# A change to a kernel

A Trainium2 kernel in raw Bass. Each change is traced through the code before it is run; then its result is given, and at the end why.

## The inputs

From the reference program:

~~~python
kernel_name = 'mk_flamingo_gated_d1_seqx_r8_9ce867'
~~~

The reference program's inputs, by name, type and shape:

~~~text
x: float32 [16, 64, 128]
ctx_1024: float32 [16, 64, 128]
mask_BxS2_bf0: bool [16, 64]
g_xattn: float32 [1]
g_ffn: float32 [1]
L0_xattn_Wq: float32 [128, 128]
L0_xattn_bq: float32 [128]
L0_xattn_Wkv: float32 [128, 256]
L0_xattn_bkv: float32 [256]
L0_xattn_Wout: float32 [128, 128]
L0_xattn_bout: float32 [128]
L0_ffn_router_w: float32 [128, 8]
L0_ffn_router_b: float32 [8]
L0_ffn_w_c_fc: float32 [8, 128, 512]
L0_ffn_b_c_fc: float32 [8, 1, 512]
L0_ffn_w_gate: float32 [8, 128, 512]
L0_ffn_b_gate: float32 [8, 1, 512]
L0_ffn_w_c_proj: float32 [8, 512, 128]
L0_ffn_b_c_proj: float32 [8, 1, 128]
~~~

## The kernel

This version passes the check below. Parts that the changes do not touch are left out, as marked.

~~~python
from contextlib import ExitStack
# ... lines 2 to 7 stand in the diff
ALU = mybir.AluOpType
ACT = mybir.ActivationFunctionType
AX_X = mybir.AxisListType.X
EPS = 1e-5
MASKED = -1.0e30
LOAD_FACTOR = 1.2
TOP_K = 2
def gated_attention_moe(nc, x, ctx_in, mask, g_xattn, g_ffn, wq, bq, wkv, bkv, wout, bout,
                        router_w, router_b, w_fc, b_fc, w_gate, b_gate, w_proj, b_proj, out):
    B, T, C = x.shape
    E = router_w.shape[1]
    F = w_fc.shape[2]
    H = 16
    D = C // H
    CAP = int(LOAD_FACTOR * TOP_K * T // E)
    P = 2 * T
    NP = B // 2
    HALF = C // 2
    HH = H // 2
    FC = F // 128
    SLOTS = 2 * CAP
    PS = E * SLOTS
    ES = B * CAP
    GROUPS = [(0, 3), (3, 3), (6, 2)]
    GW = 3 * SLOTS
    SCALE = float(D) ** -0.5
    assert P == 128 and C == 128 and D == 8 and NP == 8 and E == 8
    with ExitStack() as stack:
        def sb(name, shape, dt=F32):
            return stack.enter_context(nc.sbuf_tensor(name, shape, dt))
        def ps(name, shape):
# ... lines 39 to 49 stand in the diff
        b_rows = sb("b_rows", [77, 128])
        bT = sb("bT", [128, 77])
        bq_sb, bk_sb, bv_sb = bT[:, 72:74], bT[:, 74:76], bT[:, 76:77]
        bout_bc = sb("bout_bc", [P, C])
# ... lines 54 to 59 left out
        rw_sb = sb("rw_sb", [C, E])
        rb_bc = sb("rb_bc", [P, E])
        mask_nat = sb("mask_nat", [P, NP, T], U8)
        mask_u8 = sb("mask_u8", [64, NP, T], U8)
        penalty = sb("penalty", [64, NP, T], BF16)
        batch_row = sb("batch_row", [64, P], BF16)
        nmask = sb("nmask", [P, NP])
# ... lines 67 to 76 stand in the diff
        ident = sb("ident", [128, 128])
        hmask = sb("hmask", [P, HH])
        before = sb("before", [P, P], BF16)
        same = sb("same", [P, P], BF16)
        iota_e = sb("iota_e", [P, E])
        iota_s = sb("iota_s", [P, CAP])
# ... lines 83 to 85 left out
        veps = sb("veps", [P, NP])
        rstd = sb("rstd", [P, NP])
        stats2 = sb("stats2", [P, NP, 6])
# ... lines 89 to 108 stand in the diff
        lg = sb("lg", [P, NP, E])
        mx = sb("mx", [P, NP, 8])
        ix = sb("ix", [P, NP, 8], U32)
# ... lines 112 to 116 left out
        slotc = sb("slotc", [P, NP, E])
        dl = sb("dl", [P, NP])
        ex = sb("ex", [P, NP])
        den = sb("den", [P, NP])
        pr = sb("pr", [P, 2, NP])
# ... lines 122 to 137 stand in the diff
        p6 = ps("p6", [128, 512])
        p7 = ps("p7", [128, 512])
        OS_PS = [pT2[:, 512:1024]] * 5 + [pS[0][:, 0:512]]
        LATE = 4
        DVE_NORM = 5
        BANKS = [pS[0][:, 0:512], pS[0][:, 512:1024], pS[1][:, 0:512], pS[1][:, 512:1024]]
        X2T_PS = [p6[:, 2 * P:3 * P]] * LATE + [BANKS[p % 2][:, 0:P] for p in range(LATE, NP)]
        LG_PS = [(p7[:, C + p * E:C + (p + 1) * E] if p < LATE else BANKS[2][:, (p - LATE) * E:(p - LATE + 1) * E])
                 for p in range(NP)]
        O_PS = [p6[:, 0:2 * P]] * (NP - 1) + [BANKS[3][:, 0:2 * P]]
# ... lines 148 to 154 stand in the diff
        ld_wkv = sem("ld_wkv")
        ld_bias = sem("ld_bias")
        ld_gate = sem("ld_gate")
# ... lines 158 to 162 left out
        ld_exp = [sem(f"ld_exp{e}") for e in range(E)]
# ... lines 164 to 192 left out
        s_ps = sem("s_ps")
# ... lines 194 to 198 left out
        nan_ready = sem("nan_ready")
        lg_read = sem("lg_read")
        x2_stats = sem("x2_stats")
# ... lines 202 to 207 stand in the diff
        aT_ready = sem("aT_ready")
        y_ps = sem("y_ps")
        x2_ready = sem("x2_ready")
        xb_ready = sem("xb_ready")
        tg_ready = sem("tg_ready")
        xn2_ready = sem("xn2_ready")
        rstd2_late = sem("rstd2_late")
        xn2_late = sem("xn2_late")
# ... lines 216 to 223 left out
        slot_ready = sem("slot_ready")
        coll_ready = sem("coll_ready")
        xe_ps = sem("xe_ps")
        hg_ps = sem("hg_ps")
        h_ready = sem("h_ready")
        u_ready = sem("u_ready")
        z_ready = sem("z_ready")
# ... lines 231 to 236 left out
        yf_ps = sem("yf_ps")
        fin_ready = sem("fin_ready")
        x_v = x.rearrange("(n a) i c -> (a i) n c", a=2)
# ... lines 240 to 245 stand in the diff
            return v.rearrange("(o c) -> o c", o=1)
        def link(eng, chain, count, ins):
# ... lines 248 to 250 left out
        block = stack.enter_context(nc.Block())
        @block.sync
        def _(sp):
            for h in range(2):
                sp.dma_start(x_sb[:, h * XH:(h + 1) * XH, :], x_v[:, h * XH:(h + 1) * XH, :]).then_inc(ld_x[h], 16)
            sp.dma_start(b_rows[0:32, :], b_fc.rearrange("e o (c p) -> (e o c) p", p=128)).then_inc(ld_bias, 16)
            sp.dma_start(b_rows[32:64, :], b_gate.rearrange("e o (c p) -> (e o c) p", p=128)).then_inc(ld_bias, 16)
            sp.dma_start(b_rows[64:72, :], b_proj.rearrange("e o c -> (e o) c")).then_inc(ld_bias, 16)
            for at, vec in ((72, bq), (74, bkv[0:C])):
                sp.dma_start(b_rows[at:at + 2, :].rearrange("f (a r) -> f a r", a=2),
                             vec.rearrange("(f a r) -> f a r", f=2, a=1).broadcast_to([2, 2, HALF])
                             ).then_inc(ld_bias, 16)
            sp.dma_start(b_rows[76:77, :], row(bkv[C:2 * C])).then_inc(ld_bias, 16)
            for a in range(2):
                sp.dma_start(mask_nat[64 * a:64 * a + 64, :, :],
                              mask.rearrange("(o n a) j -> o a n j", a=2, o=1)[:, a].broadcast_to([64, NP, T])
                              ).then_inc(ld_mask, 16)
                sp.dma_start(mask_u8[32 * a:32 * a + 1, :, :],
                              mask.rearrange("(o n a) j -> o a n j", a=2, o=1)[:, a]).then_inc(ld_mask, 16)
            sp.dma_start(wout_sb[:, :], wout).then_inc(ld_wout, 16)
            sp.dma_start(bout_bc[:, :], row(bout).broadcast_to([P, C])).then_inc(ld_gate, 16)
            sp.dma_start(gx[:, :], row(g_xattn).broadcast_to([P, 1])).then_inc(ld_gate, 16)
            sp.dma_start(gf[:, :], row(g_ffn).broadcast_to([P, 1])).then_inc(ld_gate, 16)
# ... lines 274 to 282 stand in the diff
            sp.wait_ge(st_out, 32)
        @block.gpsimd
        def _(pool):
# ... lines 286 to 293 left out
            for a in range(2):
                part = hmask[64 * a:64 * a + 64, :]
                then(g.affine_select(out=part, in_=part, compare_op=ALU.is_ge, fill=0.0, base=0,
                                     pattern=[[-D, HH]], channel_multiplier=1))
                then(g.affine_select(out=part, in_=part, compare_op=ALU.is_ge, fill=0.0, base=D - 1,
                                     pattern=[[D, HH]], channel_multiplier=-1))
            g.memset(mhalf[:, :], -0.5).then_inc(c_head, 1)
            g.memset(vbd[:, 0:B * HH * 16], 0.0).then_inc(c_zero, 1)
            for h in range(2):
                lo, hi = h * XH, (h + 1) * XH
# ... lines 304 to 306 left out
            g.memset(vbd[:, B * HH * 16:], 0.0).then_inc(c_zero, 1)
            then(g.memset(batch_row[:, :], 0.0))
            g.memset(batch_row[0:1, 0:T], 1.0).then_inc(c_pair, 1)
            pool.wait_ge(c_pair, 1)
            g.memset(batch_row[32:33, T:P], 1.0).then_inc(c_pair, 1)
# ... lines 312 to 322 left out
            then(g.tensor_tensor(xt[:, :, :], x_sb[:, :, :], nanfix[:, :].unsqueeze(2).broadcast_to([P, NP, C]),
# ... lines 324 to 327 left out
            g.memset(before[0:T, T:P], 0.0).then_inc(c_route, 1)
            pool.wait_ge(c_route, 1)
            then(g.memset(same[:, :], 1.0))
            g.memset(same[0:T, T:P], 0.0).then_inc(c_route, 1)
            pool.wait_ge(c_route, 2)
            g.memset(same[T:P, 0:T], 0.0).then_inc(c_route, 1)
# ... lines 334 to 336 left out
            g.iota(iota_s[:, :], [[1, CAP]], base=1, channel_multiplier=0,
                   allow_small_or_imprecise_dtypes=True).then_inc(c_route, 1)
            pool.wait_ge(bias_y_ready, 1)
            pool.wait_ge(tg_ready, 1)
# ... lines 341 to 348 stand in the diff
                power = g.tensor_tensor(rstd2[:, p:p + 1], veps2[:, p:p + 1], mhalf[:, p:p + 1], ALU.pow)
                if p < DVE_NORM:
                    then(power)
                    g.tensor_scalar(xn2[:, p, :], x2[:, p, :], mv2[:, p, 0:1], rstd2[:, p:p + 1],
# ... lines 353 to 365 stand in the diff
            def keep_busy(bank, times):
                for _ in range(times):
                    mm(bank[:, 0:128], ident[:, :], ident[:, :], start=True, stop=True)
            pe.wait_ge(c_ident, 1)
            keep_busy(BANKS[1], 7)
            for h in range(2):
                pe.wait_ge(ld_ctx[h], 16)
                for j in range(XH):
                    last = nc.tensor.transpose(pT2[:, 512 * h + 128 * j:512 * h + 128 * j + 128],
                                               c_sb[:, h * XH + j, :], ident[:, :])
                last.then_inc(cT_ps, 1)
                keep_busy(BANKS[1], 2)
            pe.wait_ge(cT_ready, 2)
            pe.wait_ge(ld_wkv, 16)
            cTv = cT[:, :].rearrange("c (n a j) -> c a n j", a=2, j=T)
            for f in range(2):
                for a in range(2):
                    last = mm(BANKS[2 + f][64 * a:64 * a + 64, :], wkv_sb[:, HALF * f:HALF * f + HALF],
                              cTv[:, a], start=True, stop=True, tile_position=(0, 64 * a))
                last.then_inc(k_ps, 1)
            pe.wait_ge(ld_bias, 16 * 6)
            nc.tensor.transpose(BANKS[0][:, 0:77], b_rows[:, :], ident[0:77, 0:77]).then_inc(bT_ps, 1)
            for h in range(2):
                pe.wait_ge(xn_ready, h + 1)
                for j in range(XH):
                    last = nc.tensor.transpose(pT2[:, 512 * h + 128 * j:512 * h + 128 * j + 128],
                                               xn[:, h * XH + j, :], ident[:, :])
                last.then_inc(xT_ps, 1)
# ... lines 394 to 397 left out
            for f in range(2):
                for a in range(2):
                    last = mm((p6, p7)[f][64 * a:64 * a + 64, :], wq_sb[:, HALF * f:HALF * f + HALF],
                              xTv[:, a], start=True, stop=True, tile_position=(0, 64 * a))
                last.then_inc(q_ps, 1)
            kv = kbd[:, :, :].rearrange("p h (f n j) -> p f n h j", f=2, n=NP)
            def scores(p, f):
# ... lines 405 to 414 left out
                last = mm(bank, qbd[:, f, p, :, :].rearrange("p a i -> p (a i)"), kv[:, f, p],
                          start=False, stop=True)
                if f == 1:
                    last.then_inc(s_ps, 1)
            def transpose_probs(p):
                pe.wait_ge(exped, p + 1)
                for h in range(2):
# ... lines 422 to 425 left out
                    for m in range(4 * h, 4 * h + 4):
                        last = nc.tensor.transpose(
                            pT2[:, 128 * m:128 * m + 128],
                            pm[:, p % 2, 2 * m:2 * m + 2, :].rearrange("p h j -> p (h j)"), ident[:, :])
                    last.then_inc(pT_ps, 1)
            def weighted_values(p):
# ... lines 432 to 438 left out
                for a in range(2):
                    for q in range(2):
                        for r in range(4):
                            at = (2 * p + a) * 256 + 64 * r + 32 * q
                            m = 2 * r + q
                            last = mm(O_PS[p][32 * r:32 * r + 32, a * T:(a + 1) * T], vbd[:, at:at + 32],
                                      pT[:, p % 2, m * 128 + a * T:m * 128 + (a + 1) * T],
                                      start=(q == 0), stop=(q == 1), tile_position=(0, 32 * r))
                for q in range(2):
                    for r in range(4):
                        m = 2 * r + q
                        last = mm(O_PS[p][32 * r:32 * r + 32, P:2 * P], ones_q[:, q, :],
                                  pT[:, p % 2, m * 128:m * 128 + 128],
                                  start=(q == 0), stop=(q == 1), tile_position=(0, 32 * r))
                last.then_inc(o_ps, 1)
            def turn_x2(p):
                if p < LATE:
                    pe.wait_ge(aT_ready, p + 3)
                    pe.wait_ge(xn2_ready, p + 1)
                else:
                    if p >= LATE + 2:
                        pe.wait_ge(x2T_ready, p - 1)
                    if p < DVE_NORM:
                        pe.wait_ge(xn2_ready, p + 1)
                    else:
                        pe.wait_ge(xn2_late, p + 1 - DVE_NORM)
                nc.tensor.transpose(X2T_PS[p], xn2[:, p, :], ident[:, :]).then_inc(x2T_ps, 1)
            def logits(p):
                pe.wait_ge(x2T_ready, p + 1)
                pe.wait_ge(x2_ready, p + 3 if p < LATE else NP)
                mm(LG_PS[p], xn2T[:, p, :], rw_sb[:, :], start=True, stop=True).then_inc(lg_ps, 1)
            def project(p):
# ... lines 471 to 475 left out
                mm(Y_PS[p], aT[:, p % 2, :], wout_sb[:, :], start=True, stop=True).then_inc(y_ps, 1)
            def values(t):
                for b in range(8 * t, 8 * t + 8):
                    for s in range(2):
                        last = mm(pT2[64 * s:64 * s + 64, b * 64:b * 64 + 64],
                                  cT[:, b * T:(b + 1) * T], wv[:, s], start=True, stop=True,
                                  tile_position=(0, 64 * s))
                last.then_inc(v_ps, 1)
            wv = wkv_sb[:, C:2 * C].rearrange("c (m s d) -> c s m d", s=2, d=D)
# ... lines 485 to 500 left out
            mm(p7[:, 0:C], bvm[:, :], wout_sb[:, :], start=True, stop=True).then_inc(bvy_ps, 1)
            pe.wait_ge(c_quarter, 4)
            pe.wait_ge(ld_router, 32)
            for p in range(NP + 1):
                if p >= NP - 1:
                    pe.wait_ge(shifted, NP - 1)
                    keep_busy(BANKS[1], 2)
                if 1 <= p < NP - 1:
# ... lines 509 to 514 stand in the diff
                    logits(p - 6)
                if p >= 3:
# ... lines 517 to 524 stand in the diff
                    weighted_values(p - 2)
            logits(3)
            weighted_values(NP - 1)
            keep_busy(IDLE, 2)
            project(NP - 2)
            turn_x2(4)
            keep_busy(IDLE, 2)
            project(NP - 1)
            def counts(g):
                pe.wait_ge(oh_ready, 2 * g + 2)
                pe.wait_ge(c_route, 5)
                first, second = (oh[:, k, g * XH:(g + 1) * XH, :].rearrange("p n e -> p (n e)") for k in range(2))
                w = XH * E
                mm(COUNT_PS[g][:, 0:w], before[:, :], first, start=True, stop=True)
                mm(COUNT_PS[g][:, w:2 * w], before[:, :], second, start=True, stop=False)
# ... lines 540 to 548 stand in the diff
            turn_x2(6)
            keep_busy(IDLE, 2)
            turn_x2(7)
            keep_busy(IDLE, 2)
            for p in range(LATE, NP):
                logits(p)
            for n in range(XH - 1):
# ... lines 556 to 584 stand in the diff
                gr, h = divmod(i, 2)
                e0, ne = GROUPS[gr]
                w = ne * SLOTS
                if i >= 1:
                    pe.wait_ge(collT_ready, i)
                for j in range(4):
                    last = nc.tensor.transpose(pT2[0:w, 512 + 128 * j:512 + 128 * j + 128],
                                               coll[:, 4 * h + j, e0 * SLOTS:e0 * SLOTS + w], ident[:, :])
                last.then_inc(cT2_ps, 1)
            def turn_out(i):
                gr, h = divmod(i, 2)
                e0, ne = GROUPS[gr]
                w = ne * SLOTS
                pe.wait_ge(collT_ready, 6)
                if 1 <= i < 5:
                    pe.wait_ge(os_ready, i)
                pe.wait_ge(oT_ready, e0 + ne)
                for j in range(4):
                    last = nc.tensor.transpose(OS_PS[i][0:w, 128 * j:128 * j + 128],
                                               oT[:, gr, 4 * h + j, 0:w], ident[:, :])
                last.then_inc(os_ps, 1)
            def collect(i):
                gr, h = divmod(i, 2)
                w = GROUPS[gr][1] * SLOTS
                pe.wait_ge(os_ready, i + 1)
                for j in range(4):
                    last = mm((p6, p7)[h][:, 128 * j:128 * j + 128], collT[0:w, gr, 4 * h + j, :],
                              osl[0:w, i % 2, j, :], start=(gr == 0 and j == 0), stop=(gr == 2),
# ... lines 613 to 628 stand in the diff
            pe.wait_ge(u_ready, E * FC)
            turn_out(5)
            collect(4)
            collect(5)
        @block.scalar
        def _(act):
            sc = nc.scalar
            for h in range(2):
                act.dma_start(c_sb[:, h * XH:(h + 1) * XH, :], c_v[:, h * XH:(h + 1) * XH, :]).then_inc(ld_ctx[h], 16)
# ... lines 638 to 640 left out
            sc.activation(warm[:, :], ident[:, 0:1], ACT.Exp)
            for h in range(2):
                act.wait_ge(cT_ps, h + 1)
                sc.activation(cT[:, 512 * h:512 * h + 512], pT2[:, 512 * h:512 * h + 512], ACT.Copy
                              ).then_inc(cT_ready, 1)
            act.wait_ge(bT_ps, 1)
            sc.activation(bT[:, :], BANKS[0][:, 0:77], ACT.Copy).then_inc(bT_ready, 1)
            act.wait_ge(bT_ready, 1)
            act.wait_ge(k_ps, 1)
            sc.activation(ks[:, 0:512], BANKS[2], ACT.Identity, bias=bk_sb[:, 0:1]).then_inc(k_ready, 1)
            act.wait_ge(xT_ps, 2)
            sc.activation(xnT[:, 512:1024], pT2[:, 512:1024], ACT.Copy).then_inc(xT_ready, 1)
            act.wait_ge(c_head, 1)
            act.wait_ge(k_ready, 2)
            for h in range(5, 8):
                sc.activation(kbd_v[:, h, :, 0, :], ks_v[:, :, 0, :], ACT.Copy, scale=hmask[:, h:h + 1]
# ... lines 657 to 660 left out
            for h in range(2):
                for a in range(2):
                    q = slice(64 * a, 64 * a + 64)
                    sc.activation(qbd[q, 1, h * XH:h * XH + XH, a, :],
                                  p7[q, 256 * h:256 * h + 256].rearrange("p (n i) -> p n i", n=XH),
                                  ACT.Identity, bias=bqs[q, 1:2], scale=SCALE).then_inc(qbd_ready_act, 1)
            act.wait_ge(c_zero, 2)
            for t in range(2):
                act.wait_ge(v_ps, t + 1)
                src = pT2[:, 512 * t:512 * t + 512].rearrange("p (x q d) -> p x q d", q=2, d=D)
                dst = vbd[:, 2048 * t:2048 * t + 2048].rearrange("p (x w) -> p x w", w=64)
                for s in range(2):
                    for q in range(2):
                        at = 48 * q + 8 * s
                        sc.activation(dst[64 * s:64 * s + 64, :, at:at + 8], src[64 * s:64 * s + 64, :, q, :],
                                      ACT.Copy).then_inc(v_ready, 1)
            def later_keys(h):
                sc.activation(kbd_v[:, h, :, 1, :], ks_v[:, :, 1, :], ACT.Copy, scale=hmask[:, h:h + 1]
                              ).then_inc(kbd_ready_act, 1)
            act.wait_ge(ld_gate, 48)
            sc.activation(tgx[:, :], gx[:, :], ACT.Tanh).then_inc(tg_ready, 1)
            sc.activation(tgf[:, :], gf[:, :], ACT.Tanh).then_inc(tg_ready, 1)
            def exps(p):
                act.wait_ge(shifted, p + 1)
                sc.activation(pm[:, p % 2, :, :], pm[:, p % 2, :, :], ACT.Exp).then_inc(exped, 1)
            def x2T_out(p):
                act.wait_ge(x2T_ps, p + 1)
                sc.activation(xn2T[:, p, :], X2T_PS[p], ACT.Copy).then_inc(x2T_ready, 1)
            def probs_out(p):
                if p >= 2:
                    act.wait_ge(o_ps, p - 1)
                for h in range(2):
# ... lines 693 to 720 stand in the diff
                if m >= 2:
                    act.wait_ge(u_ready, m - 1)
                sc.activation(hs[:, m % 2, :], pS[m % 2][:, 0:ES], ACT.Identity,
                              bias=bfc_sb[:, e, c:c + 1]).then_inc(h_ready, 1)
            def silu(m):
                act.wait_ge(u_ready, m + 1)
                sc.activation(z[:, m % 3, :], hg[:, m % 2, :], ACT.Silu).then_inc(z_ready, 1)
            def expert_out(e):
                gr = min(e // 3, 2)
                k = e - GROUPS[gr][0]
                act.wait_ge(f_ps, e + 1)
                sc.activation(oT[:, gr, :, k * SLOTS:(k + 1) * SLOTS],
# ... lines 733 to 740 stand in the diff
                if 1 <= m <= M:
                    silu(m - 1)
        @block.vector
        def _(dve):
# ... lines 745 to 753 left out
            v.memset(qbd[:, :, :, :, :], 0.0).then_inc(qbd_zero, 1)
            for h in range(2):
                dve.wait_ge(ld_x[h], 16)
                for k in range(h * XH, (h + 1) * XH):
                    v.bn_stats(stats[:, k, :], x_sb[:, k, :]).then_inc(dve_chain, 1)
                n[0] += XH
                dve.wait_ge(dve_chain, n[0])
                for k in range(h * XH, (h + 1) * XH):
                    last = v.bn_aggr(mv[:, k, :], stats[:, k, :])
                    if k < (h + 1) * XH - 1:
                        last.then_inc(dve_chain, 1)
                        n[0] += 1
                last.then_inc(var_ready, 1)
            for h in range(2):
                dve.wait_ge(rstd_ready, h + 1)
                for k in range(h * XH, (h + 1) * XH):
                    last = v.tensor_scalar(xn[:, k, :], x_sb[:, k, :], mv[:, k, 0:1], rstd[:, k:k + 1],
                                           ALU.subtract, ALU.mult)
                last.then_inc(xn_ready, 1)
# ... lines 773 to 775 left out
            v.tensor_scalar(ks[:, 512:1024], BANKS[3], bk_sb[:, 1:2], None, ALU.add).then_inc(k_ready, 1)
            dve.wait_ge(xT_ps, 1)
            v.tensor_copy(xnT[:, 0:512], pT2[:, 0:512]).then_inc(xT_ready, 1)
# ... lines 779 to 795 left out
            v.tensor_copy(bvm[:, :], bv_sb.broadcast_to([C, P])).then_inc(bvm_ready, 1)
# ... lines 797 to 800 left out
            v.tensor_tensor(nanfix[:, :], nmask[:, :], nmask[:, :], ALU.subtract).then_inc(nan_ready, 1)
            def shift(p):
                dve.wait_ge(s_ps, p + 1)
# ... lines 804 to 815 left out
            def normalise_late(p):
                dve.wait_ge(rstd2_late, p + 1 - DVE_NORM)
                v.tensor_scalar(xn2[:, p, :], x2[:, p, :], mv2[:, p, 0:1], rstd2[:, p:p + 1],
                                ALU.subtract, ALU.mult).then_inc(xn2_late, 1)
            def best(g):
                pairs = range(g * XH, (g + 1) * XH)
                both = slice(g * XH, (g + 1) * XH)
                dve.wait_ge(ld_router, 32)
                dve.wait_ge(lg_ps, (g + 1) * XH)
                src = p7[:, C:C + XH * E] if g == 0 else BANKS[2][:, 0:XH * E]
                v.tensor_tensor(lg[:, both, :], src.rearrange("p (n e) -> p n e", e=E),
                                rb_bc[:, :].unsqueeze(1).broadcast_to([P, XH, E]), ALU.add).then_inc(lg_read, 1)
# ... lines 828 to 844 left out
            for p in range(NP + 1):
                if p < NP:
                    shift(p)
                if p == 1:
                    dve.wait_ge(bvy_ps, 1)
                    dve.wait_ge(ld_gate, 48)
                    v.tensor_tensor(bias_y[:, :], p7[:, 0:C], bout_bc[:, :], ALU.add).then_inc(bias_y_ready, 1)
# ... lines 852 to 857 left out
            def choices(g):
                pairs = slice(g * XH, (g + 1) * XH)
# ... lines 860 to 866 left out
            def places(g):
                pairs = slice(g * XH, (g + 1) * XH)
                w = XH * E
                dve.wait_ge(pos_ps, g + 1)
                dve.wait_ge(oh_ready, 2 * g + 2)
                for k, pos in ((0, pos0), (1, pos1)):
                    v.scalar_tensor_tensor(out=pos[:, pairs, :].rearrange("p n e -> p (n e)"),
                                           in0=COUNT_PS[g][:, k * w:(k + 1) * w], scalar=1.0,
                                           in1=oh[:, k, pairs, :].rearrange("p n e -> p (n e)"),
# ... lines 876 to 878 left out
                then(v.tensor_tensor(slot[:, pairs, :], pos0[:, pairs, :], pos1[:, pairs, :], ALU.add))
            def dispatching(lo, hi, a):
                q = slice(64 * a, 64 * a + 64)
                dvw = disp[q, lo:hi, :].rearrange("p n (e a s) -> p (n e) a s", a=2, s=CAP)
                v.tensor_tensor(dvw[:, :, a, :],
                                slot[q, lo:hi, :].rearrange("p n e -> p (n e)").unsqueeze(2)
                                .broadcast_to([T, (hi - lo) * E, CAP]),
                                iota_s[q, :].unsqueeze(1).broadcast_to([T, (hi - lo) * E, CAP]), ALU.is_equal
# ... lines 887 to 890 left out
            choices(0)
            residual(NP - 1)
# ... lines 893 to 899 stand in the diff
            choices(1)
            v.tensor_tensor(dl[:, :], mx[:, :, 1], mx[:, :, 0], ALU.subtract).then_inc(dl_ready, 1)
            places(1)
# ... lines 903 to 911 stand in the diff
                dve.wait_ge(h_ready, m + 1)
                if m >= 2:
                    dve.wait_ge(z_ready, m - 1)
# ... lines 915 to 920 stand in the diff
                dve.wait_ge(cT2_ps, i + 1)
                v.tensor_copy(collT[0:w, gr, 4 * h:4 * h + 4, :].rearrange("s n t -> s (n t)"),
                              pT2[0:w, 512:1024]).then_inc(collT_ready, 1)
            def slots_out(i):
                gr, h = divmod(i, 2)
                w = GROUPS[gr][1] * SLOTS
# ... lines 927 to 929 left out
                v.tensor_copy(osl[0:w, i % 2, :, :].rearrange("s n c -> s (n c)"),
                              OS_PS[i][0:w, :]).then_inc(os_ready, 1)
            def weights():
# ... lines 933 to 936 left out
                for k, w in ((0, pw0), (1, pw1)):
                    v.tensor_tensor(w[:, :, :], oh[:, k, :, :],
                                    pr[:, k, :].unsqueeze(2).broadcast_to([P, NP, E]), ALU.mult
                                    ).then_inc(dve_chain, 1)
                v.tensor_scalar(slotc[:, :, :], slot[:, :, :], float(CAP), None, ALU.min).then_inc(dve_chain, 1)
# ... lines 942 to 963 stand in the diff
            slots_out(4)
            slots_out(5)
            for h in range(2):
                dve.wait_ge(yf_ps, 5 + h)
                v.scalar_tensor_tensor(out=fin[:, 4 * h:4 * h + 4, :].rearrange("p n c -> p (n c)"),
                                       in0=(p6, p7)[h][:, :], scalar=tgf[:, 0:1],
# ... lines 970 to 976 left out
def kernel(**inputs):
# ... lines 978 to 983 left out
    for name in _INS:
        a = _np.ascontiguousarray(inputs[name])
        arrays[f"in_{name}_dram"] = a
        args.append(nc.dram_tensor(f"in_{name}_dram", a.shape, _mybir.dt.from_np(a.dtype), kind="ExternalInput").ap())
    for i, (shape, dtype) in enumerate(_OUTS):
        dt = _mybir.dt.from_np(_np.dtype(dtype))
        args.append(nc.dram_tensor(f"out_{i}_dram", shape, dt, kind="ExternalOutput").ap())
# ... lines 991 to 994 left out
~~~

## The check

Each version is built for the chip and then run in the instruction-level simulator with its race detector on. The run must end, and the outputs must be finite and agree with the reference within bounds. A version can fail by a data race, a semaphore race, a deadlock, NaN or inf, wrong values, a read of memory that it has not written, or a refusal by the build. The simulator fills memory that was never written with NaN and refuses most reads of bytes that still belong to an earlier tile. The race detector takes semaphore waits and drains, with what follows from them, as order. Queue order serves between TensorE's matmuls and transposes, except in the row-tile case below; on another engine it does not order a compute instruction's write after an earlier compute instruction's read, whatever the distance. It also counts as data races, when nothing orders them, two engines on one PSUM bank and 32-partition quadrant, reads included; two matmuls from different row tiles of one tiling mode into one bank and quadrant; and two Pool instructions in which different Q7 cores both read or both write the same 16 partitions, the cores being counted from each operand's start partition. A wait on an engine's compute instruction covers its earlier compute instructions. Most reads of SBUF or PSUM bytes last written under another tensor's name are refused, padding included.

## Change 1, to the kernel above

~~~diff
--- before.py
+++ after.py
@@ -2,6 +2,7 @@
 import concourse.bass as bass
 from concourse import mybir
 F32 = mybir.dt.float32
+F32R = mybir.dt.float32r
 BF16 = mybir.dt.bfloat16
 U8 = mybir.dt.uint8
 U32 = mybir.dt.uint32
@@ -39,11 +40,9 @@
             return stack.enter_context(nc.psum_tensor(name, shape, F32))
         def sem(name):
             return stack.enter_context(nc.semaphore(name))
-        x_sb = sb("x_sb", [P, NP, C])
         c_sb = sb("c_sb", [P, NP, C])
         xn = sb("xn", [P, NP, C])
         xnT = sb("xnT", [C, NP * P])
-        cT = sb("cT", [C, NP * P])
         wq_sb = sb("wq_sb", [C, C])
         wkv_sb = sb("wkv_sb", [C, 2 * C])
         wout_sb = sb("wout_sb", [C, C])
@@ -67,10 +66,10 @@
         live = sb("live", [P, NP])
         rlive = sb("rlive", [P, NP])
         nanfix = sb("nanfix", [P, NP])
-        xt = sb("xt", [P, NP, C])
-        wfc_sb = sb("wfc_sb", [C, E, F])
-        wg_sb = sb("wg_sb", [C, E, F])
-        wp_sb = sb("wp_sb", [128, E, FC, C])
+        w_hi_first = sb("w_hi_first", [128, E // 2, 3, F], F32R)
+        with nc.sbuf_tensor("w_raw", [128, E, 3, F], F32) as w_raw:
+            pass
+        w_lo = sb("w_lo", [128, E, 3, F], F32R)
         bfc_sb = bT[:, 0:E * FC].rearrange("p (e c) -> p e c", e=E)
         bg_sb = bT[:, E * FC:2 * E * FC].rearrange("p (e c) -> p e c", e=E)
         bp_sb = bT[:, 2 * E * FC:2 * E * FC + E]
@@ -89,20 +88,13 @@
         mv2 = sb("mv2", [P, NP, 2])
         veps2 = sb("veps2", [P, NP])
         rstd2 = sb("rstd2", [P, NP])
-        ks = sb("ks", [P, 2 * NP * T])
-        kbd = sb("kbd", [P, HH, 2 * NP * T])
-        qbd = sb("qbd", [P, 2, NP, 2, T])
-        vbd = sb("vbd", [P, B * HH * 32])
-        pm = sb("pm", [P, 2, H, T])
         negmax = sb("negmax", [P, NP, H])
         ones_q = sb("ones_q", [P, 2, 32])
         rden = sb("rden", [C, 2, P])
         bvm = sb("bvm", [C, P])
         bias_y = sb("bias_y", [P, C])
-        pT = sb("pT", [P, 2, HH * P])
         aT = sb("aT", [C, 2, P])
         tb = sb("tb", [P, C])
-        xb = sb("xb", [P, NP, C])
         x2 = sb("x2", [P, NP, C])
         xn2 = xn
         xn2T = xnT[:, :].rearrange("c (n t) -> c n t", n=NP)
@@ -122,16 +114,36 @@
         pw0 = sb("pw0", [P, NP, E])
         pw1 = sb("pw1", [P, NP, E])
         pw = sb("pw", [P, NP, E])
-        disp = sb("disp", [P, NP, PS])
+        with ExitStack() as attention:
+            def early(name, shape, dt=F32):
+                return attention.enter_context(nc.sbuf_tensor(name, shape, dt))
+            disp = early("disp", [P, NP, PS], F32R)
+            xn2_hi = early("xn2_hi", [P, NP, C], F32R)
+            xn2_lo = early("xn2_lo", [P, NP, C], F32R)
+            kbd = early("kbd", [P, HH, 2 * NP * T])
+            qbd = early("qbd", [P, 2, NP, 2, T])
+            ks = early("ks", [P, 2 * NP * T])
+            cT = early("cT", [C, NP * P])
+            x_sb = early("x_sb", [P, NP, C])
+            pm = early("pm", [P, 2, H, T])
+            pT = early("pT", [P, 2, HH * P])
+            vbd = early("vbd", [P, B * HH * 32])
+        collT = sb("collT", [128, 3, NP, P])
+        osl = sb("osl", [128, 2, 4, C])
+        hs = sb("hs", [128, 2, ES])
+        w_hi_last = sb("w_hi_last", [128, E // 2, 3, F], F32R)
         coll = sb("coll", [P, NP, PS])
-        kflat = kbd[:, :, :].rearrange("p h x -> p (h x)")
-        collT = kflat[:, 0:3 * NP * P].rearrange("p (g n t) -> p g n t", g=3, n=NP)
-        oT = kflat[:, 3 * NP * P:3 * NP * (P + GW)].rearrange("p (g n w) -> p g n w", g=3, n=NP)
-        xe = vbd[:, 0:E * NP * SLOTS].rearrange("p (e n s) -> p e n s", e=E, n=NP)
-        hs = sb("hs", [128, 2, ES])
+        oT = sb("oT", [C, 3, NP, GW])
+        xe_hi = sb("xe_hi", [C, E, NP, SLOTS], F32R)
+        xe_lo = sb("xe_lo", [C, E, NP, SLOTS], F32R)
         hg = sb("hg", [128, 2, ES])
         z = sb("z", [128, 3, ES])
-        osl = sb("osl", [128, 2, 4, C])
+        z_hi = sb("z_hi", [128, 4, ES], F32R)
+        z_lo = sb("z_lo", [128, 4, ES], F32R)
+        def w_hi(e, k):
+            return (w_hi_first, w_hi_last)[e // (E // 2)][:, e % (E // 2), k, :]
+        xt = x_sb
+        xb = x_sb
         fin = c_sb
         pS = [ps(f"pS{r}", [128, 1024]) for r in range(2)]
         pT2 = ps("pT2", [128, 1024])
@@ -148,7 +160,8 @@
         Y_PS = [p7[:, 0:C]] * (NP - 1) + [BANKS[2][:, 0:C]]
         IDLE = pT2[:, 512:1024]
         COUNT_PS = [pT2[:, 0:512], BANKS[0]]
-        XE_PS = [pT2[:, 0:512], BANKS[3], p6[:, :], p7[:, :], BANKS[1], BANKS[2], BANKS[0], BANKS[3]]
+        XE_PS = [(pT2[:, 0:512], BANKS[3]), (p6[:, :], p7[:, :])] * 2 + [
+            (BANKS[1], pT2[:, 0:512]), (BANKS[2], p6[:, :]), (BANKS[0], p7[:, :]), (BANKS[3], pT2[:, 512:1024])]
         ld_x = [sem(f"ld_x{h}") for h in range(2)]
         ld_ctx = [sem(f"ld_ctx{h}") for h in range(2)]
         ld_wq = sem("ld_wq")
@@ -202,6 +215,13 @@
         disp_zero = sem("disp_zero")
         xe_ready_act = sem("xe_ready_act")
         xe_ready_dve = sem("xe_ready_dve")
+        w_hi_ready = sem("w_hi_ready")
+        w_lo_ready = sem("w_lo_ready")
+        xn2_hi_ready = sem("xn2_hi_ready")
+        xn2_lo_ready = sem("xn2_lo_ready")
+        z_hi_ready = sem("z_hi_ready")
+        z_lo_ready = sem("z_lo_ready")
+        coll_zero = sem("coll_zero")
         pT_ps = sem("pT_ps")
         pT_ready = sem("pT_ready")
         o_ps = sem("o_ps")
@@ -240,6 +260,8 @@
         c_v = ctx_in.rearrange("(n a) i c -> (a i) n c", a=2)
         out_v = out.rearrange("(n a) i c -> (a i) n c", a=2)
         XH = NP // 2
+        ACT_UNITS = [0, 2, 4, 6, 8, 10, 12, 12]
+        POOL_UNITS = [2, 4, 6, 8, 10, 12, 12, 12]
         ks_v = ks[:, :].rearrange("p (f g x) -> p f g x", f=2, g=2)
         kbd_v = kbd[:, :, :].rearrange("p h (f g x) -> p h f g x", f=2, g=2)
         def row(v):
@@ -274,9 +296,10 @@
             sp.dma_start(rw_sb[:, :], router_w).then_inc(ld_router, 16)
             sp.dma_start(rb_bc[:, :], row(router_b).broadcast_to([P, E])).then_inc(ld_router, 16)
             for e in range(E):
-                sp.dma_start(wfc_sb[:, e, :], w_fc[e]).then_inc(ld_exp[e], 16)
-                sp.dma_start(wg_sb[:, e, :], w_gate[e]).then_inc(ld_exp[e], 16)
-                sp.dma_start(wp_sb[:, e, :, :], w_proj[e].rearrange("(c p) o -> p c o", p=128)).then_inc(ld_exp[e], 16)
+                sp.dma_start(w_raw[:, e, 0, :], w_fc[e]).then_inc(ld_exp[e], 16)
+                sp.dma_start(w_raw[:, e, 1, :], w_gate[e]).then_inc(ld_exp[e], 16)
+                sp.dma_start(w_raw[:, e, 2, :].rearrange("p (c o) -> p c o", o=C),
+                             w_proj[e].rearrange("(c p) o -> p c o", p=128)).then_inc(ld_exp[e], 16)
             for h in range(2):
                 sp.wait_ge(fin_ready, h + 1)
                 sp.dma_start(out_v[:, h * XH:(h + 1) * XH, :], fin[:, h * XH:(h + 1) * XH, :]).then_inc(st_out, 16)
@@ -341,8 +364,18 @@
             then(g.tensor_scalar(tb[:, :], bias_y[:, :], tgx[:, 0:1], None, ALU.mult))
             g.tensor_tensor(xb[:, :, :], xt[:, :, :], tb[:, :].unsqueeze(1).broadcast_to([P, NP, C]),
                             ALU.add).then_inc(xb_ready, 1)
-            g.memset(disp[:, :, :], 0.0).then_inc(disp_zero, 1)
-            g.memset(coll[:, :, :], 0.0).then_inc(disp_zero, 1)
+            g.memset(disp[:, :, :].bitcast(F32), 0.0).then_inc(disp_zero, 1)
+            def remainder(u):
+                e, k = divmod(u, 3)
+                pool.wait_ge(w_hi_ready, u + 1)
+                g.tensor_tensor(w_lo[:, e, k, :], w_raw[:, e, k, :], w_hi(e, k).bitcast(F32), ALU.subtract
+                                ).then_inc(w_lo_ready, 1)
+            def remainder_x(h):
+                pairs = slice(h * XH, (h + 1) * XH)
+                pool.wait_ge(xn2_hi_ready, h + 1)
+                g.tensor_tensor(xn2_lo[:, pairs, :], xn2[:, pairs, :], xn2_hi[:, pairs, :].bitcast(F32),
+                                ALU.subtract).then_inc(xn2_lo_ready, 1)
+            done = 0
             for p in range(NP):
                 pool.wait_ge(x2_stats, p + 1)
                 then(g.tensor_scalar(veps2[:, p:p + 1], mv2[:, p, 1:2], EPS, None, ALU.add))
@@ -353,13 +386,33 @@
                                     ALU.subtract, ALU.mult).then_inc(xn2_ready, 1)
                 else:
                     power.then_inc(rstd2_late, 1)
-            for a in range(2):
-                pool.wait_ge(slot_ready, a + 1)
+                for u in range(done, POOL_UNITS[p]):
+                    remainder(u)
+                done = POOL_UNITS[p]
+                if p == NP - 3:
+                    remainder_x(0)
+            remainder_x(1)
+            pool.wait_ge(s_ps, NP)
+            g.memset(coll[:, :, :], 0.0).then_inc(coll_zero, 1)
+            for u in range(done, 3 * E):
+                remainder(u)
+            def round_z(m):
+                pool.wait_ge(z_ready, m + 1)
+                g.tensor_copy(z_hi[:, m % 4, :], z[:, m % 3, :]).then_inc(z_hi_ready, 1)
+            def weigh(i):
+                a, c = divmod(i, 4)
+                pool.wait_ge(slot_ready, i // 2 + 1)
                 q = slice(64 * a, 64 * a + 64)
-                cv = coll[q, :, :].rearrange("p n (e a s) -> p (n e) a s", a=2, s=CAP)[:, :, a, :]
-                pv = pw[q, :, :].rearrange("p n e -> p (n e)").unsqueeze(2).broadcast_to([T, NP * E, CAP])
+                pairs = slice(2 * c, 2 * c + 2)
+                cv = coll[q, pairs, :].rearrange("p n (e a s) -> p (n e) a s", a=2, s=CAP)[:, :, a, :]
+                pv = pw[q, pairs, :].rearrange("p n e -> p (n e)").unsqueeze(2).broadcast_to([T, 2 * E, CAP])
                 g.tensor_tensor(cv, cv, pv, ALU.mult).then_inc(coll_ready, 1)
-                pool.wait_ge(coll_ready, a + 1)
+            for m in range(E * FC):
+                if 4 <= m < 12:
+                    pool.wait_ge(z_hi_ready, m)
+                    weigh(m - 4)
+                    pool.wait_ge(coll_ready, m - 3)
+                round_z(m)
         @block.tensor
         def _(pe):
             mm = nc.tensor.matmul
@@ -509,6 +562,8 @@
                     scores(p + 1, 0)
                 if p >= 1:
                     transpose_probs(p - 1)
+                if p >= 5:
+                    turn_x2(p - 5)
                 if 1 <= p < NP - 1:
                     scores(p + 1, 1)
                 if p >= 6:
@@ -517,8 +572,6 @@
                     if p == 3:
                         pe.wait_ge(bias_y_ready, 1)
                     project(p - 3)
-                if p >= 5:
-                    turn_x2(p - 5)
                 if p == NP:
                     keep_busy(BANKS[1], 2)
                 if p >= 2:
@@ -540,9 +593,14 @@
                 mm(COUNT_PS[g][:, w:2 * w], same[:, :], first, start=False, stop=True).then_inc(pos_ps, 1)
             def dispatch(n):
                 pe.wait_ge(disp_ready, (2, 2, 2, 2, 4, 4, 6, 6)[n])
-                if n == NP - 1:
-                    pe.wait_ge(xe_ready_act, 2)
-                mm(XE_PS[n][:, 0:PS], xn2[:, n, :], disp[:, n, :], start=True, stop=True).then_inc(xe_ps, 1)
+                pe.wait_ge(xn2_hi_ready, n // XH + 1)
+                pe.wait_ge(xn2_lo_ready, n // XH + 1)
+                for k, part in ((0, xn2_hi), (1, xn2_lo)):
+                    if 2 <= n < XH:
+                        pe.wait_ge(xe_ready_act, 2 * n + k - 3)
+                    elif n == XH and k == 0:
+                        pe.wait_ge(xe_ready_act, 2 * XH)
+                    mm(XE_PS[n][k][:, 0:PS], part[:, n, :], disp[:, n, :], start=True, stop=True).then_inc(xe_ps, 1)
             turn_x2(5)
             counts(0)
             keep_busy(IDLE, 4)
@@ -556,29 +614,36 @@
                 dispatch(n)
             counts(1)
             dispatch(XH - 1)
-            keep_busy(IDLE, 1)
             for n in range(XH, NP):
                 dispatch(n)
-            keep_busy(IDLE, 1)
+            def three_passes(out, lhs_hi, lhs_lo, rhs_hi, rhs_lo, start, stop):
+                mm(out, lhs_hi, rhs_hi, start=start, stop=False)
+                mm(out, lhs_lo, rhs_hi, start=False, stop=False)
+                return mm(out, lhs_hi, rhs_lo, start=False, stop=stop)
             def up(m):
                 e, c = divmod(m, FC)
                 if m < 2:
-                    pe.wait_ge(xe_ready_act, 6)
-                    pe.wait_ge(xe_ready_dve, 2)
+                    pe.wait_ge(xe_ready_act, 2 * XH + XH)
+                    pe.wait_ge(xe_ready_dve, XH)
                 else:
                     pe.wait_ge(u_ready, m - 1)
                 if c == 0:
-                    pe.wait_ge(ld_exp[e], 48)
-                rhs = xe[:, e, :, :].rearrange("c n s -> c (n s)")
-                mm(pS[m % 2][:, 0:ES], wfc_sb[:, e, 128 * c:128 * c + 128], rhs, start=True, stop=True)
-                mm(pS[m % 2][:, 512:512 + ES], wg_sb[:, e, 128 * c:128 * c + 128], rhs,
-                   start=True, stop=True).then_inc(hg_ps, 1)
+                    pe.wait_ge(w_hi_ready, 3 * e + 3)
+                    pe.wait_ge(w_lo_ready, 3 * e + 3)
+                rhs_hi, rhs_lo = (t[:, e, :, :].rearrange("c n s -> c (n s)") for t in (xe_hi, xe_lo))
+                for k in range(2):
+                    last = three_passes(pS[m % 2][:, 512 * k:512 * k + ES], w_hi(e, k)[:, 128 * c:128 * c + 128],
+                                        w_lo[:, e, k, 128 * c:128 * c + 128], rhs_hi, rhs_lo, True, True)
+                last.then_inc(hg_ps, 1)
             def down(m):
                 e, c = divmod(m, FC)
-                pe.wait_ge(z_ready, m + 1)
+                pe.wait_ge(z_hi_ready, m + 1)
+                pe.wait_ge(z_lo_ready, m + 1)
                 if c == 0 and e >= 1:
                     pe.wait_ge(oT_ready, e)
-                last = mm(pT2[:, 0:ES], wp_sb[:, e, c, :], z[:, m % 3, :], start=(c == 0), stop=(c == FC - 1))
+                last = three_passes(pT2[:, 0:ES], w_hi(e, 2)[:, 128 * c:128 * c + 128],
+                                    w_lo[:, e, 2, 128 * c:128 * c + 128], z_hi[:, m % 4, :], z_lo[:, m % 4, :],
+                                    c == 0, c == FC - 1)
                 if c == FC - 1:
                     last.then_inc(f_ps, 1)
             def turn_coll(i):
@@ -613,16 +678,16 @@
                               skip_group_check=True)
                 last.then_inc(yf_ps, 1)
             M = E * FC
-            extra = {10: lambda: (pe.wait_ge(coll_ready, 2), turn_coll(0)), 11: lambda: turn_coll(1),
-                     12: lambda: turn_coll(2), 13: lambda: turn_coll(3), 14: lambda: turn_coll(4),
-                     15: lambda: turn_coll(5),
-                     16: lambda: turn_out(0), 17: lambda: (collect(0), turn_out(1)), 19: lambda: collect(1),
-                     27: lambda: turn_out(2), 28: lambda: (collect(2), turn_out(3)), 29: lambda: collect(3)}
-            for m in range(M + 2):
+            extra = {15: lambda: (pe.wait_ge(coll_ready, 8), turn_coll(0)), 16: lambda: turn_coll(1),
+                     17: lambda: turn_coll(2), 18: lambda: turn_coll(3), 19: lambda: turn_coll(4),
+                     20: lambda: turn_coll(5),
+                     21: lambda: turn_out(0), 22: lambda: (collect(0), turn_out(1)), 24: lambda: collect(1),
+                     28: lambda: turn_out(2), 29: lambda: (collect(2), turn_out(3)), 30: lambda: collect(3)}
+            for m in range(M + 3):
                 if m < M:
                     up(m)
-                if m >= 2:
-                    down(m - 2)
+                if m >= 3:
+                    down(m - 3)
                 if m in extra:
                     extra[m]()
             turn_out(4)
@@ -693,28 +758,59 @@
                     act.wait_ge(pT_ps, 2 * p + h + 1)
                     sc.activation(pT[:, p % 2, 512 * h:512 * h + 512], pT2[:, 512 * h:512 * h + 512],
                                   ACT.Copy).then_inc(pT_ready, 1)
-            for p in range(NP + 5):
-                if 1 <= p <= NP:
+            def round_w(u):
+                e, k = divmod(u, 3)
+                if k == 0:
+                    act.wait_ge(ld_exp[e], 48)
+                sc.activation(w_hi(e, k), w_raw[:, e, k, :], ACT.Copy).then_inc(w_hi_ready, 1)
+            def round_x(h):
+                pairs = slice(h * XH, (h + 1) * XH)
+                if h == 0:
+                    act.wait_ge(xn2_ready, XH)
+                else:
+                    act.wait_ge(xn2_ready, DVE_NORM)
+                    act.wait_ge(xn2_late, NP - DVE_NORM)
+                sc.activation(xn2_hi[:, pairs, :], xn2[:, pairs, :], ACT.Copy).then_inc(xn2_hi_ready, 1)
+            done = 0
+            for p in range(NP):
+                if p >= 1:
                     probs_out(p - 1)
                 if p >= 5:
                     x2T_out(p - 5)
-                if p < NP:
-                    exps(p)
+                exps(p)
                 if p in (0, 1):
                     for h in (4 + 2 * p, 5 + 2 * p):
                         later_keys(h)
-            def slots_in(n):
-                act.wait_ge(xe_ps, n + 1)
-                sc.activation(xe[:, :, n, :], XE_PS[n][:, 0:PS].rearrange("c (e s) -> c e s", e=E),
+                for u in range(done, ACT_UNITS[p]):
+                    round_w(u)
+                done = ACT_UNITS[p]
+            probs_out(NP - 1)
+            x2T_out(3)
+            round_x(0)
+            act.wait_ge(s_ps, NP)
+            for u in range(done, done + 6):
+                round_w(u)
+            x2T_out(4)
+            x2T_out(5)
+            round_w(done + 6)
+            x2T_out(6)
+            x2T_out(7)
+            round_x(1)
+            def slots_in(n, k):
+                act.wait_ge(xe_ps, 2 * n + k + 1)
+                sc.activation((xe_hi, xe_lo)[k][:, :, n, :], XE_PS[n][k][:, 0:PS].rearrange("c (e s) -> c e s", e=E),
                               ACT.Copy).then_inc(xe_ready_act, 1)
             for n in range(XH):
-                slots_in(n)
+                for k in range(2):
+                    slots_in(n, k)
             act.wait_ge(dl_ready, 1)
             sc.activation(ex[:, :], dl[:, :], ACT.Exp).then_inc(ex_ready, 1)
             act.wait_ge(tg_ready, 2)
             sc.activation(warm[:, :], tgf[:, :], ACT.Silu)
-            slots_in(4)
-            slots_in(6)
+            for n in range(XH, NP):
+                slots_in(n, 0)
+            for u in range(done + 7, 3 * E):
+                round_w(u)
             def hidden(m):
                 e, c = divmod(m, FC)
                 act.wait_ge(hg_ps, m + 1)
@@ -733,8 +829,8 @@
                               pT2[:, 0:ES].rearrange("c (n s) -> c n s", n=NP), ACT.Identity,
                               bias=bp_sb[:, e:e + 1]).then_inc(oT_ready, 1)
             M = E * FC
-            for m in range(M + 3):
-                if m >= FC + 2 and m % FC == 2:
+            for m in range(M + 4):
+                if m >= FC + 3 and m % FC == 3:
                     expert_out(m // FC - 1)
                 if m < M:
                     hidden(m)
@@ -893,7 +989,7 @@
             normalise_late(6)
             places(0)
             normalise_late(7)
-            dve.wait_ge(disp_zero, 2)
+            dve.wait_ge(disp_zero, 1)
             dispatching(0, XH, 0)
             dispatching(0, XH, 1)
             best(1)
@@ -903,9 +999,9 @@
             for lo in (XH, XH + 2):
                 for a in range(2):
                     dispatching(lo, lo + 2, a)
-            for i in (5, 7):
-                dve.wait_ge(xe_ps, i + 1)
-                v.tensor_copy(xe[:, :, i, :], XE_PS[i][:, 0:PS].rearrange("c (e s) -> c e s", e=E)
+            for i in range(XH, NP):
+                dve.wait_ge(xe_ps, 2 * i + 2)
+                v.tensor_copy(xe_lo[:, :, i, :], XE_PS[i][1][:, 0:PS].rearrange("c (e s) -> c e s", e=E)
                               ).then_inc(xe_ready_dve, 1)
             def gate(m):
                 e, c = divmod(m, FC)
@@ -915,6 +1011,10 @@
                 v.scalar_tensor_tensor(out=hg[:, m % 2, :], in0=pS[m % 2][:, 512:512 + ES],
                                        scalar=bg_sb[:, e, c:c + 1], in1=hs[:, m % 2, :],
                                        op0=ALU.add, op1=ALU.mult).then_inc(u_ready, 1)
+            def remainder_z(m):
+                dve.wait_ge(z_hi_ready, m + 1)
+                v.tensor_tensor(z_lo[:, m % 4, :], z[:, m % 3, :], z_hi[:, m % 4, :].bitcast(F32), ALU.subtract
+                                ).then_inc(z_lo_ready, 1)
             def coll_out(i):
                 gr, h = divmod(i, 2)
                 w = GROUPS[gr][1] * SLOTS
@@ -942,22 +1042,29 @@
                 n[0] += 3
                 dve.wait_ge(dve_chain, n[0])
                 then(v.tensor_tensor(pw[:, :, :], pw0[:, :, :], pw1[:, :, :], ALU.add))
-            def reads_of(a):
+            def reads_of(i):
+                a, h = divmod(i, 2)
                 q = slice(64 * a, 64 * a + 64)
-                cv = coll[q, :, :].rearrange("p n (e a s) -> p (n e) a s", a=2, s=CAP)[:, :, a, :]
-                v.tensor_tensor(cv, slotc[q, :, :].rearrange("p n e -> p (n e)").unsqueeze(2)
-                                .broadcast_to([T, NP * E, CAP]),
-                                iota_s[q, :].unsqueeze(1).broadcast_to([T, NP * E, CAP]), ALU.is_equal
+                pairs = slice(h * XH, (h + 1) * XH)
+                if i == 0:
+                    dve.wait_ge(coll_zero, 1)
+                cv = coll[q, pairs, :].rearrange("p n (e a s) -> p (n e) a s", a=2, s=CAP)[:, :, a, :]
+                v.tensor_tensor(cv, slotc[q, pairs, :].rearrange("p n e -> p (n e)").unsqueeze(2)
+                                .broadcast_to([T, XH * E, CAP]),
+                                iota_s[q, :].unsqueeze(1).broadcast_to([T, XH * E, CAP]), ALU.is_equal
                                 ).then_inc(slot_ready, 1)
             M = E * FC
-            after = {10: ("c", 0), 11: ("c", 1), 12: ("c", 2), 13: ("c", 3), 14: ("c", 4), 15: ("c", 5),
-                     16: ("o", 0), 17: ("o", 1), 27: ("o", 2), 28: ("o", 3)}
-            for m in range(M):
-                gate(m)
+            after = {15: ("c", 0), 16: ("c", 1), 17: ("c", 2), 18: ("c", 3), 19: ("c", 4), 20: ("c", 5),
+                     21: ("o", 0), 22: ("o", 1), 28: ("o", 2), 29: ("o", 3)}
+            for m in range(M + 1):
+                if m < M:
+                    gate(m)
                 if m == 1:
                     weights()
-                if m in (2, 4):
-                    reads_of((m - 2) // 2)
+                if m >= 1:
+                    remainder_z(m - 1)
+                if 2 <= m < 6:
+                    reads_of(m - 2)
                 if m in after:
                     kind, i = after[m]
                     (coll_out if kind == "c" else slots_out)(i)
~~~

### Trace

1. The hunks in order.
 - `F32R` is added.
 - The old `x_sb`, `cT`, `ks`, `kbd`, `qbd`, `vbd`, `pm`, `pT`, `xt`, `xb` and weight buffers are removed.
 - `w_hi_first` is added. `w_raw` is opened and closed at once, and `w_lo` is allocated after it.
 - The `attention` stack holds `disp`, `xn2_hi`, `xn2_lo`, `kbd`, `qbd`, `ks`, `cT`, `x_sb`, `pm`, `pT`, `vbd`. It closes, and `collT`, `osl`, `hs`, `w_hi_last`, `coll`, `oT`, `xe_hi`, `xe_lo`, `hg`, `z`, `z_hi`, `z_lo` follow over it. `xt` and `xb` become `x_sb`.
 - `XE_PS` becomes pairs; new semaphores and unit lists appear; the weight DMAs go to `w_raw`.
 - Pool gains `remainder`, `remainder_x`, `round_z` and an eight-part `weigh`.
 - PE moves `turn_x2` earlier, splits `dispatch`, and uses `three_passes` with `down` at distance 3.
 - Act gains `round_w` and `round_x`. DVE gains `remainder_z` and a four-part `reads_of`.

2. Sizes per partition. T=64, NP=8, C=128, E=8, B=16. From `E * FC` bias rows 0:32, E*FC=32, so FC=4 and F=512. CAP=int(1.2*2*64//8)=19 (153.6//8=19). SLOTS=38, PS=304, ES=304, GW=114.
 - `w_hi_first`: 4*3*512*4=24576 bytes. `w_lo`, over `w_raw`: 49152.
 - Attention: disp 9728, xn2_hi 4096, xn2_lo 4096, kbd 8*1024*4=32768, qbd 2*8*2*64*4=8192, ks 4096, cT 4096, x_sb 4096, pm 2*16*64*4=8192, pT 8192, vbd 16*8*32*4=16384. Total 103936.
 - Late: collT 3*8*128*4=12288, osl 4096, hs 2432, w_hi_last 24576, coll 9728, oT 3*8*114*4=10944, xe_hi 9728, xe_lo 9728, hg 2432, z 3648, z_hi 4864, z_lo 4864. Total 99328.
 - If the attention scope is stack-like, the maximum is 103936. The sum with 24576 and 49152 is 177664, leaving about 35 KiB of the 208 KiB for the rest.
 - The rest: c_sb, xn, xnT, x2 at 4096 each, wkv 1024, wq 512, wout 512, bT 308, b_rows 512, mask_nat 512, mask_u8 512, penalty 1024, ident 512, negmax 512, rden 1024, bvm 512, bias_y 512, aT 1024, tb 512, bout_bc 512, before and same 512, and eight to ten [P,NP,E] buffers of 256 bytes plus oh 256. That is near 30 KiB, and the passing code's similar small buffers stay. It is within a few KiB of full, but the left-out lines prevent an exact total. The late set is smaller than the early set by 4608, so allocations after it fit under the same peak.

3. Does `w_lo` over `w_raw` clobber data? Both are [128,E,3,F], so `w_lo[e,k]` lies on the bytes of `w_raw[e,k]`. `remainder(u)` reads `w_raw[:, e, k, :]` and writes the same bytes in place, elementwise at equal addresses. `round_w(u)` reads `w_raw` before; `pool.wait_ge(w_hi_ready, u + 1)` orders it. DMA writes precede through `act.wait_ge(ld_exp[e], 48)`, then Act to Pool. No later read uses `w_raw`. PE reads `w_lo`, written under that name. This closes.

4. Late offsets against attention offsets, base 0.
 - Early: disp 0-9728; xn2_hi -13824; xn2_lo -17920; kbd -50688; qbd -58880; ks -62976; cT -67072; x_sb -71168; pm -79360; pT -87552; vbd -103936.
 - Late: collT 0-12288; osl -16384; hs -18816; w_hi_last 18816-43392; coll 43392-53120; oT -64064; xe_hi -73792; xe_lo -83520; hg -85952; z -89600; z_hi -94464; z_lo -99328.

5. `w_hi_last` lies in kbd. Its writers are units 12 to 23. In the Act loop `ACT_UNITS` ends at 12, and then `act.wait_ge(s_ps, NP)` precedes `round_w(12)`. `s_ps` increments on the last scores matmul with f==1, so all reads of kbd and qbd are done. kbd writers are ordered before the scores. `coll` covers kbd's end and qbd's start: `pool.wait_ge(s_ps, NP)` precedes its memset. This closes.

6. `xe_hi` at 64064-73792 lies on cT, x_sb and pm; `xe_lo` at 73792-83520 on pm and pT. The writer is `slots_in` after `xe_ps`. cT is read by PE `values`, before dispatch in PE order. x_sb/xb is read by DVE `residual(7)`, which is issued before `dispatching`; does dispatch(0) cover it? `disp_ready` 2 is a later DVE increment, and a wait on an engine's compute instruction covers its earlier compute instructions. pm is read by the PE transposes and written by Act exps: the transposes precede on PE. DVE shift of pm precedes. pT is read by `weighted_values(NP-1)`, before dispatch on PE, and Act receives `xe_ps` from PE. DVE writes `xe_lo` after its own wait on `xe_ps`. This closes.

7. `oT` at 53120-64064 lies on qbd, ks and cT, all early; it is written after `f_ps`. `hs` at 16384-18816 lies on xn2_lo and kbd; it is written after `hg_ps`, which follows all dispatches on PE. Does Pool's write of xn2_lo complete before? dispatch waits `xn2_lo_ready`. `z` at 85952 and `z_hi` lie on pT/vbd, last read by PE before. `hg` lies on pT. `osl` on xn2_hi and xn2_lo is written after `os_ps`. `collT` on disp and xn2_hi is written after `cT2_ps`, at m=15. All close.

8. `x_sb` is now `xt` and `xb`. The Pool tensor_tensor writes x_sb in place; other readers are DVE bn_stats and the xn tensor_scalar. Pool waits `nan_ready`, a DVE increment issued after the xn tensor_scalar in printed order, though the Pool wait itself sits in the left-out lines; nanfix is made by DVE, so some such wait must stand there. `xb` then rewrites, after the `then` chain. This closes as far as printed.

9. PE order. `turn_x2(p-5)` moved ahead of scores(p+1,1): it waits `aT_ready` p-2, from project(p-5)'s precursor, and `xn2_ready` p-4. At p=5 it waits aT_ready 3 and xn2_ready 1. aT(2) is made by DVE after o_ps of weighted_values(2), issued at p=4. Before the move, the wait stood after project(2) at p=5. xn2_ready 1 needs x2 of pair 0, from y_ps of project(0) at p=3. DVE at p=4 shifts pair 4, then runs the residual lines. aT(2) needs `o_ps` 3, from p=4, so nothing held behind turn_x2 is needed unless DVE waits first on shift(p) for s_ps 6 (issued at p=4) or 7 (p=5, after turn_x2). DVE iteration 6 begins with shift(6), needing s_ps 7. If aT(2) is made in iteration 5 or earlier, no cycle arises. 
 `project(2)` at p=5 consumes aT(2) in the same PE iteration, so aT(2) comes in an early enough iteration.

10. The Act/Pool chain. Pool at p=k takes `remainder` up to unit 2k+1, which needs `w_hi_ready` 2k+2 from Act iteration k+1. xn2(k) therefore needs Act iteration k, while `x2T_out(k)` sits at Act iteration k+5. `remainder_x(0)` at Pool p=5 needs `round_x(0)`, after the Act loop, which needs only `xn2_ready` 4 and x2T of pair 3. `round_x(1)` needs `xn2_ready` 5, done at p=4, and `xn2_late` 3, whose `rstd2_late` follows `remainder_x(0)`. There is no cycle.

11. PSUM in dispatch. n=2,k=0 reuses pT2[0:512] after `xe_ready_act` 1; n=2,k=1 after 2; n=3 after 3 and 4; n=4 after 8. These match Act's (n,k) order. Pairs 4-7 use eight distinct banks. `up(0)` waits 12 on Act (8 + 4) and 4 on DVE. BANKS[0] held counts(1), read by `places(1)` before `disp_ready` 6. p6 holds both O_PS and X2T: turn_x2(0) waits aT_ready 3, after weighted_values(2), the last one issued. The guard of weighted_values(3) against Act's x2T read is in left-out lines; before the move, turn_x2 stood next to the same weighted_values.

12. Expert rings. `round_z(m)` writes z_hi[m%4], last read by down(m-4) at PE iteration m-1, ahead of up(m); `z_ready` m+1 derives from `hg_ps` m+1. `remainder_z(m-4)` precedes gate(m). silu(m) reuses z[m%3]; remainder_z(m-3) and, through its wait, round_z(m-3) precede gate(m). `expert_out(e)` at m=4e+7 needs down(4e+3) at PE iteration 4e+6. The last is m=35, inside `range(M + 4)`.

13. `weigh` i=0..7 waits `slot_ready` 1,1,2,2,3,3,4,4, matching reads_of's halves. Its waits on `z_hi_ready` m and `coll_ready` m-3 separate it from neighbours whose Q7 cores are counted from partition 0. turn_coll waits 8 at m=15, after Pool m=11.

14. Operand types. Every new matmul pairs F32R with F32R, N=304. F32R values are read back through `bitcast(F32)`. disp is zeroed through an F32 bitcast, and zero needs no rounding; the Trainium skill does not say whether a builder objects. hi and lo in three passes keep near-fp32 accuracy.

15. Forecast: a pass is likeliest. The riskiest new access is `w_hi_last` over kbd, closed by `act.wait_ge(s_ps, NP)`. The residual risks are the SBUF total and the builder's view of F32R.

Verdict before the run: it passes the check (chance of passing: 73 in 100).

### Result

The version passed the check.

## Why change 1 passed

A near version failed with a data race:

~~~text
RaceCondition: Serialization hazard (Pool instruction with Q7 core 4 reading SBUF partitions 64-79 then Pool instruction with Q7 core 0 reading SBUF partitions 64-79): the earlier instruction is Pool instruction #103 and engine Pool is only synchronized with Pool instructions through #102 when the current instruction issues; two Q7 cores both reading, or both writing, the same 16 SBUF partitions at the same time can corrupt data and hang the Pool engine (seen on trn2 hardware). Make the Pool engine wait for the earlier instruction's completion before it issues the current one.
Earlier instruction:
[cut]
~~~

From that version to this one:

~~~diff
--- before.py
+++ after.py
@@ -410,9 +410,7 @@
             for m in range(E * FC):
                 if 4 <= m < 12:
-                    if m > 4:
-                        pool.wait_ge(coll_ready, m - 4)
+                    pool.wait_ge(z_hi_ready, m)
                     weigh(m - 4)
-                    if m == 11:
-                        pool.wait_ge(coll_ready, 8)
+                    pool.wait_ge(coll_ready, m - 3)
                 round_z(m)
         @block.tensor
~~~

The place that broke in the near version is the Pool loop where `weigh` stands between `round_z` calls. `round_z` operands start at partition 0, so core 4 handles partitions 64-79. For i of 4 to 7, `weigh(i)` has a=1 and starts at partition 64, so core 0 handles 64-79. The message states the rule: two Pool instructions in which different Q7 cores both read, or both write, the same 16 partitions need a wait for the earlier one's completion.

In the near version, at m=8, the only coll_ready wait asked for 4, which covers `weigh(3)`, not `round_z(7)` issued after it. `weigh(4)` then followed `round_z(7)` unguarded. That matches the message's core 4 then core 0 on 64-79 and its earlier instruction #103 with Pool synchronized only through #102. The message does not name the operations, so #103 as `round_z(7)` is likely.

Here `pool.wait_ge(z_hi_ready, m)` at m=8 needs 8 increments, which are `round_z(0)` to `round_z(7)`. In the other direction, `pool.wait_ge(coll_ready, m - 3)` at m=8 needs 5, so `weigh(4)` is complete before `round_z(8)`. The near version had that second wait only at m=11; the failure in that direction is not run.

On a chip. No chip run of this version is shown, and a pass in the simulator leaves that open.

The trace in hindsight. Step 13 decided it: the two waits around `weigh`. Step 15 ranked `w_hi_last` over `kbd` as riskiest; that place also closes, through `act.wait_ge(s_ps, NP)`.

Step 9 is false in "from project(p-5)'s precursor": `aT_ready` p-2 is aT(p-3), which `project(p - 3)` uses, 2 at p=5. Its close, "so aT(2) comes in an early enough iteration", does not follow: in the old order scores(6,1) already preceded project(2), so aT(2) could have come after shift(6). The run settles that no deadlock arises. Step 10 is false in "which needs only `xn2_ready` 4 and x2T of pair 3": on Act `round_x(0)` also stands behind `probs_out(NP - 1)`, whose last wait is for `pT_ps` 16; the run shows that no cycle results.

The totals 103936, 99328 and 177664 recount correctly. Steps 2, 8, 9 and 11 rested partly on left-out lines; the result settles the SBUF total and F32R acceptance by the builder.

To carry over. When Pool work on partitions starting at 64 is interleaved with Pool work starting at partition 0, count the Q7 cores from each operand's start, and check for a completion wait in both directions, before and after.
